# A change to a kernel

A Trainium2 kernel in raw Bass. Each change is traced through the code before it is run; then its result is given, and at the end why.

## The inputs

The reference program's inputs, by name, type and shape:

~~~text
x: float32 [16, 128, 256]
ctx_2048: float32 [16, 128, 256]
mask_BxS2_if1: int32 [16, 128]
L0_attn_W_to_kv: float32 [64, 256]
L0_attn_W_compress: float32 [32, 64]
L0_attn_ln_gamma: float32 [32]
L0_attn_ln_beta: float32 [32]
L0_attn_W_q_comp: float32 [32, 32]
L0_attn_W_kv_comp: float32 [64, 32]
L0_attn_W_comp2lat: float32 [64, 32]
L0_attn_W_out_res: float32 [256, 64]
L0_attn_b_out_res: float32 [256]
L0_xattn_w_q: float32 [256, 256]
L0_xattn_w_k: float32 [64, 256]
L0_xattn_w_v: float32 [64, 256]
L0_xattn_w_o: float32 [256, 256]
L0_xattn_b_o: float32 [256]
L0_ffn_gate_weight: float32 [32, 256]
L0_ffn_gate_up_proj: float32 [32, 192, 256]
L0_ffn_down_proj: float32 [32, 256, 96]
~~~

## The kernel

This version passes the check below. Parts that the changes do not touch are left out, as marked.

~~~python
import itertools
import concourse.bass as bass
from concourse import mybir
from contextlib import ExitStack
NB, P, D = 16, 128, 256
KC = D // P
NE, NI, TOP = 32, 96, 8
SENT = 7
NG, HG, HD = 8, 4, 8
GD = NG * HD
DL, DC = 64, 32
QR = GD // 2
CR = 3 * QR
KR = CR + 1
MR = KR + NG
BIG = 1e30
EPS = 1e-5
KEEP = 0.8
H = 64
VW = 66
VP = P + 16
NTOK = NB * P
SLOTS = NTOK // P
NFULL = NTOK * SENT // P
# ... lines 25 to 31 stand in the diff
NLATE = NBLK - NA
DUMMY = NE * (SLOTS + 1)
REG = SLOTS + 1
ROW = D + NE + TOP + 1
PITCH = 304
NRING = 5
# ... lines 38 to 44 stand in the diff
C1 = 3 * P + 4 * DC + NG
C2 = P + NE + NE + NFULL + SLOTS + NE + 4 + TOP + NB + 1
PERIOD = 18.74
AT = {
    "PE": {"r4": -3.9, "r6": 0.5, "r7": 3.5, "kv": 5.8, "r8": 6.8, "r9": 7.9, "r11": 9.9, "r12": 11.9, "kT": 11.0, "r13": 15.3,
           "wqs": 16, "r15": 18.5, "r16": 20.4, "r17": 23.7, "r17b": 25.7, "mx0": 27.1, "mx1": 27.7, "mx2": 28.4, "mx3": 29.2, "mx4": 30.1, "mx5": 31,
           "c": 32.9, "sm": 34.4, "s0": 34.5, "s1": 35.6, "s2": 36.1, "s3": 36.6, "s4": 36.8, "s5": 37.6, "pv0": 38.9, "pv1": 40.2,
           "vt": 43.5, "oT": 46.6, "wo": 50.8, "xT": 56.9, "lg": 58.0, "rk": 62.9, "la1": 74.5 + (SEEN - 1) * PERIOD,
           "la2": 80 + (SEEN - 1) * PERIOD, "la3": 86.2 + (SEEN - 1) * PERIOD},
    "ACT": {"mk": -7, "r7": 5.7, "kv": 6.3, "r8": 7.3, "r10": 8.2, "r11": 9.3, "r12": 12, "kT": 11.5, "r15": 18.9, "r16": 21.4,
           "r17": 24.6, "r17b": 26.4, "c": 33.8, "s0": 34.9, "s1": 36.4, "s2": 37, "s3": 37.6, "s4": 38.1, "s5": 39.4, "pv1": 41.8,
           "oT": 46.9, "xT": 57.8, "g1": 60.1},
    "DVE": {"r1": -17.3, "mi": -9.85, "r4": -3.1, "r5": -1.5, "r6": 1.1, "r7": 4.8, "mk": 6, "kv": 7.6, "r9": 8.6, "r10": 14.1, "r13": 16.1,
           "wqc": 17, "r16": 22.2, "mx0": 27.9, "mx1": 28.6, "mx2": 29.3, "mx3": 30.2, "mx4": 31, "mx5": 31.5,
            "vt": 43.5, "wo": 51.8, "n3": 55.7, "g1": 58.7, "g2": 60.6, "g3": 61.3, "g4": 61.5, "g5": 61.8, "g6": 62.1,
           "po": 62.9, "g7": 64, "g8": 73.7, "g9": 74.2, "g10": 75.2, "g11": 75.4, "g12": 75.6, "g13": 75.8, "la1": 77.4 + (SEEN - 1) * PERIOD,
           "la2": 83 + (SEEN - 1) * PERIOD, "la3": 86.5 + (SEEN - 1) * PERIOD},
    "POOL": {"r1": -12, "r4": -2.2, "r7": 3.9, "r13": 17.4, "kL": 29.5, "r17": 46.3, "wo": 51.5, "xT": 60, "sc0": 74.6, "sc1": 77.4, "sc2": 80.5,
           "sc3": 82.6, "sc4": 84.5, "sc5": 86.4, "sc6": 87.7},
    "SP": {"ldx": -6.0, "ldc": -2.0, "n3": 42.5, **{f"w{n}": 25.0 + 12.0 * n for n in range(10)}}}
ONCE = {"mi", "mk", "wqs", "wqc", "la1", "la2", "la3"} | {f"w{n}" for n in range(10)}
PAIR0, PAIR = 47.1, 3.2
SOON = {"g7": (0, -1.2, 0), **{f"g{n}": (-6, -10.6, -12.5) for n in range(8, 14)}, **{f"sc{k}": (-5, -9.26 + 1.1 * k - (0, 2.8, 5.9, 8, 9.9, 11.8, 13.1)[k], -11 + 1.1 * k - (0, 2.8, 5.9, 8, 9.9, 11.8, 13.1)[k]) for k in range(SENT)}}
END = {
    "PE": {"oT": 46.9, "wo": 50.1, "xT": 53.3, "lg": 56.5, "rk": 59.7},
    "ACT": {"oT": 47.3, "xT": 53.6, "g1": 57},
    "DVE": {"wo": 50.6, "n3": 52.2, "g1": 56.9, "g2": 57.9, "g3": 58, "g4": 58.1, "g5": 58.2, "po": 60.3, "g6": 61, "g7": 61.1},
    "POOL": {"r17": 28.5, "wo": 51.3}}
PAIRS = {
    "PE": {"T0": 41.5, "T1": 41.6, "G0": 45.2, **{f"P{q}": PAIR0 + PAIR * q for q in range(EARLY)}, "cn": 59.8, "pk": 63},
    "ACT": {"xt0": 42, "xt1": 42.1, "th0": 46.6, **{f"P{q}": PAIR0 + 0.4 + PAIR * q for q in range(EARLY)}},
    "DVE": {**{f"me{q}": PAIR0 - 2.7 + PAIR * q for q in range(EARLY + 1)}, "me0": 44.2, **{f"ab{q}": PAIR0 - 0.3 + PAIR * q for q in range(EARLY + 1)}, "ab0": 47,
            "cn": 60.5, "pl": 63.8},
    "POOL": {"st0": 56, "st1": 57.5, "st2": 59, "st3": 60.5, "st4": 65.2},
    "SP": {}}
def when(engine, step, at, b):
    if b == NB - 1 and step in END.get(engine, {}):
        at = END[engine][step]
    elif b >= SEEN and step in SOON:
        at += SOON[step][b - SEEN]
    return at + PERIOD * b
ORDER = {e: [(s, b) for _, s, b in sorted([(when(e, s, at, b), s, b) for s, at in steps.items() for b in range(NB) if s not in ONCE or b == 0]
                                          + [(at + PERIOD * (NB - 1), s, 0) for s, at in PAIRS[e].items()])] for e, steps in AT.items()}
ENDING = [(s, NB - 1) for s in ("oT", "wo", "xT", "lg", "rk")]
READ = {"kv": ("klo", 1), "kT": ("KA", 1), **{f"mx{u}": ("rmax", u + 1) for u in range(6)}, "c": ("Q3c", 2),
        **{f"s{i}": ("e", i + 1) for i in range(6)}, "vt": ("on", 1),
        "oT": ("oT2_sb", 1), "wo": ("x2", 1), "xT": ("xT_sb", 1), "lg": ("eall", 1), "rk": ("pt", 1),
# ... lines 92 to 94 left out
def decoder_kernel(nc, x, xT, ctxT, maskT, wgu, wd, gateT, wtokv, wcompT, woutresT, wc2l, wqkv, gb, bout, bo,
# ... lines 96 to 98 left out
    with ExitStack() as ctx:
# ... lines 100 to 108 left out
        parts = nc.dram_tensor("parts", (NTOK * SENT, D), f32, kind="Internal").ap()
# ... lines 110 to 141 left out
        x2 = sb("x2", [P, NB, D])
        ctx_all = sb("ctx_all", [P, 2 * D])
        ctx_sb = [ctx_all[:, p * D:(p + 1) * D].rearrange("p (k n) -> p k n", k=KC) for p in range(2)]
        mcol = sb("mcol", [P, NB], i32)
        padcol = sb("padcol", [P, NB])
# ... lines 147 to 159 left out
        Q2 = [Q2_all[:, p * 2 * HG * P:(p + 1) * 2 * HG * P].rearrange("p (f a h n) -> p f a h n", f=2, a=2, h=HG) for p in range(2)]
        kN = two("kN", [P, 2, MR + 1], f32r)
        kN3 = [k[:, :, 0:CR].rearrange("p f (t c) -> p f t c", t=3) for k in kN]
        KA_all = sb("KA", [P, 2 * NG * P], f32r)
        KA = [KA_all[:, p * NG * P:(p + 1) * NG * P].rearrange("p (g m) -> p g m", g=NG) for p in range(2)]
        va, vaL = two("va", [P, 2 * VP]), two("vaL", [P, 2 * VP])
        va_g = [v[:, :].rearrange("p (n w) -> p n w", n=2)[:, :, 0:P].rearrange("p n (k c) -> p n k c", c=32) for v in va]
        vaL_g = [v[:, :].rearrange("p (n w) -> p n w", n=2)[:, :, 0:P].rearrange("p n (i k c) -> p n i k c", k=2, c=32) for v in vaL]
        NM = sb("NM", [P, 4, 32])
        PT = sb("PT", [P, NG, HG, P])
        KL = sb("KL", [P, NG * H], f32r)
        VC = sb("VC", [P, 2, HG, P])
        rdx = two("rdx", [P, NG * HG])
        rowb = two("rowb", [P, PITCH])
        nlmax = [one(), one()]
        ev, mr1, mr2 = two("ev", [P, NE + TOP]), sb("mr1", [P, NE + TOP]), sb("mr2", [P, NE + TOP])
        e8, e7, kept, out8, e8k = (sb(n, [P, TOP]) for n in ("e8", "e7", "kept", "out8", "e8k"))
        tot, rtot, ksum, rk = (one() for _ in range(4))
        cum = [sb(f"cum{n}", [P, 2 * TOP]) for n in range(4)]
        M16, Msum = two("M16", [P, NE], bf16), two("Msum", [P, NE], bf16)
        ce0, pt = sb("ce0", [P, NE]), sb("pt", [P, NE])
        idx = two("idx", [P, TOP], i32)
        stack, seen4 = sb("stack", [P, 5 * NE], bf16), sb("seen4", [P, 4 * NE], bf16)
        cc, jnk = sb("cc", [P, 3]), con[:, P:P + 5 * SLOTS].rearrange("p (n s) -> p n s", n=5)
        ge, oh = con[:, P + 5 * SLOTS:P + 5 * SLOTS + NLATE], sb("oh", [P, NLATE])
        begun, old, whole, low, nmine, excl, incl, v2, vr, taken = (one() for _ in range(10))
        NPICK = 2 * NLATE
        pick, pickp = sb("pick", [P, NPICK]), sb("pickp", [P, NE])
        found = pool_a[:, 8 * PITCH:8 * PITCH + NPICK]
        tbl_i = sb("tbl_i", [P, 2 * NBLK + NE], i32)
        tbl_f, mine = sb("tbl_f", [P, NBLK]), sb("mine", [P, NBLK])
        pad = sb("pad", [P, PITCH])
        xblk = [u.rearrange("p (j d) -> p j d", j=2) for u in [pool_a[:, n * 2 * PITCH:(n + 1) * 2 * PITCH] for n in range(4)]
                + [u[:, :, :, :].rearrange("p a t c -> p (a t c)")[:, 0:2 * PITCH].bitcast(f32) for u in qN]]
        flat, room = PT[:, :, :, :].rearrange("p s h n -> p (s h n)"), iter(range(0, 4096, 2 * NI))
        def shared(n):
            return [flat[:, at:at + n] for at in (next(room) for _ in range(2))]
        dst_all = sb("dst_all", [P, 2 * NDST], i32)
        kjnk, ksl, dst = con[:, 3 * P - 4 * TOP:3 * P].rearrange("p (n k) -> p n k", n=4), two("ksl", [P, 2]), [dst_all[:, 2 * n:2 * n + 2] for n in range(NDST)]
        wjnk, wsl = con[:, 3 * P:3 * P + 4 * NE].rearrange("p (a e) -> p a e", a=4), two("wsl", [P, 2])
        th, av, hv = ([u.rearrange("p (j n) -> p j n", j=2) for u in shared(2 * NI)] for _ in range(3))
        xTb = [flat[:, at:at + 2 * D].rearrange("p (j d) -> p j d", j=2) for at in (1536, 2048)]
        yb = [flat[:, at:at + 2 * D].rearrange("p (j d) -> p j d", j=2) for at in (2560, 3072, 3584)] + [wq_sb[:, :, :], ctx_all[:, :].rearrange("p (j d) -> p j d", j=2), sb("yb5", [P, 2, D])[:, :, :]]
        hTb = [VC[0:NI, n, 0:2, :] for n in range(2)]
        spent = wgu_sb[:, :, :, :].rearrange("p k e n -> p (k e n)")
        NFIN = 5
        fin = [pool_a[:, 18 * D - SENT * D:]] + [u[:, 0:SENT * D].bitcast(f32) for u in (KA_all, Q2_all)] + [spent[:, n * SENT * D:(n + 1) * SENT * D] for n in range(2)]
# ... lines 207 to 213 stand in the diff
        END_PS = bank[7][:, :]
        def ring_bank(use, b):
            if (use, b) in ENDING:
                return END_PS
            return RING[TURN[use, b] % NRING]
        PER = dict(Q2=2, Q3c=2, qT=2, mx=6, rmax=6, s=6, e=6, pv=2, cu=4, gu=2, keep=2, mr1=2, e8=2, fsum=4)
        names = ("wsum w_tok w_first w_kv w_small w_more wgu wd setup_v setup_g setup_p folded zw "
                 "cen mv1 xeps c mvc rsc chat chatT chT qkv rc rsn qk v_sb qkT qkT_sb "
                 "ss smax p rden pT pT_sb oT oT_sb o1 x1 mv2 rs2 x1b x1nT x1nT_sb q qh ql qT Q2 "
                 "kv klo va vl kl kT KA pc tokrow pad padded "
                 "mx rmax cT Q3c s e pv vc vt rdx on oT2 oT2_sb wo x2 ve mv3 rs3 x2n "
                 "xT xT_sb lg nlmax eall e8 mr1 M16 rtot cu keep e8k mr2 ce0 rk ce rnk pt p8 idx ms "
                 "tab snap grp cums pick lists "
                 "XT xtc gu th av bv hT hts Y yc w k dst fsum fadd").split()
        S = {n: ctx.enter_context(nc.semaphore("s_" + n)) for n in names}
        def several(name, n):
            S[name] = [ctx.enter_context(nc.semaphore(f"s_{name}{k}")) for k in range(n)]
        for name, n in (("rest", 2), ("x_in", 2), ("xT_in", 2), ("ctx_in", 2), ("sc", 2), ("bl", FEED), ("pr", FEED), ("fin", NFIN), ("out", 4)):
            several(name, n)
        def nth(name, b, k=1):
            return b * PER.get(name, 1) + k
        def landed(b, n=1):
            return 16 * n * (b // 2 + 1)
        def pads(eng, experts):
            for n in experts:
                row = eng.value_load(tbl_i[0:1, 2 * NBLK + n:2 * NBLK + n + 1], min_val=0, max_val=NE * REG * P - P)
                eng.dma_start(rows[bass.ds(row, P), :], pad[:, :]).then_inc(S["padded"], 16)
        def stored(eng, q):
            eng.wait_ge(S["pr"][q % FEED], 32 * (q // FEED) + 16 * BLOCKS[q])
        block = ctx.enter_context(nc.Block())
        def schedule(engine, steps):
            for step, b in ORDER[engine]:
                steps[step](b)
        @block.sync
        def _(sp):
            def small(name, *loads):
                for dst, src in loads:
                    sp.dma_start(dst, src).then_inc(S[name], 16)
            def ldx_both(b):
                sp.dma_start(xin[b % 2][:, :], x[b]).then_inc(S["x_in"][b % 2], 16)
                sp.dma_start(xinT[b % 2].rearrange("p (k n) -> p k n", k=KC), xT[b]).then_inc(S["xT_in"][b % 2], 16)
            def ldx(b):
                if b >= 2:
                    sp.wait_ge(S["x1"], nth("x1", b - 2))
                if b != 1:
                    ldx_both(b)
                if b == 0:
                    small("w_first", (con[:, :], con1))
                    small("w_small", (l_outres, woutresT), (l_c2l, wc2l), (gb_sb[:, :], gb))
                    sp.wait_ge(S["zw"], 2)
                    small("w_small", (wqkv_sb[0:DC, :], wqkv), (wback[DC:DC + 1, :], bout))
            def ldc(b):
                if b >= 2:
                    sp.wait_ge(S["kv"], nth("kv", b - 2))
                sp.dma_start(ctx_sb[b % 2][:, :, :], ctxT[b]).then_inc(S["ctx_in"][b % 2], 16)
                if b == 0:
                    small("w_kv", (wkv_sb[:, :, :], wkv))
                    ldx_both(1)
                    small("w_kv", (mcol[:, :], maskT))
                    small("w_more", (wq_sb[:, :, :], wq), (wo_sb[:, :, :], wo), (gate_sb[:, :, :], gateT))
                    small("w_more", (bo_sb[:, :], bo))
                    small("w_more", (cob[:, :], con2))
            def w(n):
                def f(_):
                    if n < 8:
                        k, e = n // 4, n % 4 * 8
                        small("wgu", (wgu_sb[:, k, e:e + 8, :], wgu[:, k, e:e + 8, :]))
                    else:
                        e = (n - 8) * 16
                        small("wd", (wd_sb[:, e:e + 16, :], wd[:, e:e + 16, :]))
                return f
            def n3(b):
                if b == 1:
                    sp.wait_ge(S["pad"], 2)
                    sp.dma_start(rows[NE * REG * P:, :], pad[:, :]).then_inc(S["padded"], 16)
            def store(b):
                sp.wait_ge(S["fadd"], nth("fadd", b))
                sp.dma_start(out[b], total[b % 4]).then_inc(S["out"][b % 4], 16)
            schedule("SP", {"ldx": ldx, "ldc": ldc, "n3": n3, **{f"w{n}": w(n) for n in range(10)}})
            sp.wait_ge(S["lists"], 1)
            for p in range(2):
                sp.wait_ge(S["sc"][p], 16 * SENT * ((SEEN + 1 - p) // 2))
            sp.wait_ge(S["x1b"], NB)
            sp.wait_ge(S["x1nT"], NB)
            kept = []
            for q in range(NPAIR):
                if 2 * q == NA:
                    sp.wait_ge(S["lists"], 4)
                    sp.wait_ge(S["padded"], 16 * (NE + 1))
                    for p in range(2):
                        sp.wait_ge(S["sc"][p], 16 * SENT * NB // 2)
                blk = [sp.value_load(tbl_i[0:1, at:at + 1], min_val=0, max_val=NE * REG) for at in range(NBLK + 2 * q, NBLK + 2 * q + BLOCKS[q])]
                if q == 4:
                    sp.wait_ge(S["qT"], nth("qT", NB - 1, 2))
                if q >= FEED:
                    sp.wait_ge(S["XT"], nth("XT", q - FEED))
                    sp.wait_ge(S["w"], nth("w", q - FEED))
                    sp.wait_ge(S["dst"], nth("dst", q - FEED))
                for j in range(BLOCKS[q]):
                    sp.dma_start(xblk[q % FEED][:, j, 0:ROW], rows[bass.ds(blk[j] * P, P), 0:ROW]).then_inc(S["bl"][q % FEED], 16)
                if q == min(PADS_SP):
                    sp.wait_ge(S["lists"], 3)
                pads(sp, PADS_SP.get(q, ()))
# ... lines 317 to 322 stand in the diff
            for n in range(4):
                sp.wait_ge(S["out"][n], 16 * NB // 4)
        @block.gpsimd
        def _(pool):
            gp = nc.gpsimd
            gp.memset(pad[:, :], 0.0).then_inc(S["pad"], 1)
            gp.memset(wqkv_sb[:, :], 0.0).then_inc(S["zw"], 1)
            gp.memset(wback[:, :], 0.0).then_inc(S["zw"], 1)
            gp.memset(half[:, :], -0.5).then_inc(S["setup_g"], 1)
            gp.memset(eps[:, :], EPS).then_inc(S["setup_g"], 1)
            for p in range(2):
                gp.memset(chT[p][:, :], 0.0).then_inc(S["setup_g"], 1)
                gp.memset(v_sb[p][:, DC:], 1.0).then_inc(S["setup_g"], 1)
            for p in range(2):
                gp.memset(qkT[p][:, :, :], 0.0).then_inc(S["setup_g"], 1)
                gp.memset(oT_sb[p][:, :], 0.0).then_inc(S["setup_g"], 1)
            gp.memset(NM[:, :, :], 1.0).then_inc(S["setup_g"], 1)
            pool.wait_ge(S["setup_g"], 2)
            pool.wait_ge(S["mv1"], 1)
            gp.tensor_scalar(xeps[0][:, :], mv["ln1"][0][:, 1:2], EPS, EPS, ALU.add, ALU.mult).then_inc(S["xeps"], 1)
            for p in range(2):
                gp.memset(va[p][:, :], 0.0).then_inc(S["setup_g"], 1)
                gp.memset(vaL[p][:, :], 0.0).then_inc(S["vl"], 1)
                pool.wait_ge(S["vl"], 3 * p + 1)
                for k in range(2):
                    gp.memset(vaL_g[p][k * H:k * H + H, :, :, k, HD:HD + 1], 1.0).then_inc(S["vl"], 1)
                    pool.wait_ge(S["vl"], 3 * p + 2 + k)
                pool.wait_ge(S["setup_g"], 12 + 4 * p)
                gp.memset(va_g[p][:, :, :, HD:HD + 1], 1.0).then_inc(S["setup_g"], 1)
                gp.memset(ev[p][:, NE:], -5.0).then_inc(S["setup_g"], 1)
                gp.memset(rowb[p][:, ROW:], 0.0).then_inc(S["setup_g"], 1)
            gp.memset(e7[:, SENT:], -5.0).then_inc(S["setup_g"], 1)
            gp.memset(stack[:, 0:NE], 0.0).then_inc(S["setup_g"], 1)
            for c in cum:
                gp.memset(c[:, 0:TOP], 0.0).then_inc(S["setup_g"], 1)
            gp.memset(ones[:, :], 1.0).then_inc(S["setup_g"], 1)
            gp.memset(ones16[:, :], 1.0).then_inc(S["setup_g"], 1)
            gp.memset(Msum[1][:, :], 0.0).then_inc(S["setup_g"], 1)
            steps_done = itertools.count(1)
            def inv_std(ln, sm, sr, b, floor=None):
                pool.wait_ge(S[sm], nth(sm, b))
                gp.tensor_tensor(veps[ln][b % 2][:, :], mv[ln][b % 2][:, 1:2], (floor or eps)[:, :], ALU.add).then_inc(S["ve"], 1)
                pool.wait_ge(S["ve"], next(steps_done))
                gp.tensor_tensor(rstd[ln][b % 2][:, :], veps[ln][b % 2][:, :], half[:, :], ALU.pow).then_inc(S[sr], 1)
            def r1(b):
                if b > 0:
                    pool.wait_ge(S["mv1"], nth("mv1", b))
# ... lines 370 to 391 left out
            def xT(b):
                if b == 0:
                    pool.wait_ge(S["w_more"], 5 * 16)
                if b >= 2:
                    pool.wait_ge(S["sc"][b % 2], landed(b - 2, SENT))
                if b == 0:
                    gp.tensor_copy(pad[:, ROW - 1:ROW], tok8[:, NB:NB + 1]).then_inc(S["pad"], 1)
# ... lines 399 to 409 left out
            def scatter(q):
                pool.wait_ge(S["yc"], nth("yc", q))
                pool.wait_ge(S["dst"], nth("dst", q))
                for j in range(BLOCKS[q]):
                    gp.indirect_dma_start(out=parts, out_offset=bass.IndirectOffsetOnAxis(ap=dst[q % NDST][:, j:j + 1], axis=0),
                                          in_=yb[q % FEED][:, j, :], in_offset=None, bounds_check=NTOK * SENT - 1, oob_is_err=False).then_inc(S["pr"][q % FEED], 16)
            schedule("POOL", {"kL": kL, "r1": r1, "r4": r4, "r7": r7, "r13": r13, "r17": r17, "wo": wo_, "xT": xT, **{f"sc{k}": sc(k) for k in range(SENT)},
# ... lines 417 to 420 left out
        def _(act):
# ... lines 422 to 499 left out
                    last.then_inc(S["Q3c"], 1)
            def s_(i):
                def f(b):
                    act.wait_ge(S["s"], nth("s", b, i + 1))
                    if b > 0 and i % 3 == 0:
                        act.wait_ge(S["pv"], nth("pv", b - 1, i // 3 + 1))
                    ac.activation(PT[:, i, :, :].rearrange("p h n -> p (h n)"), ring_bank(f"s{i}", b)[:, :], ACT.Exp,
                                  scale=float(HD) ** -0.5).then_inc(S["e"], 1)
                return f
            def pv(b):
                act.wait_ge(S["pv"], nth("pv", b, 2))
                if b >= 2:
                    act.wait_ge(S["vt"], nth("vt", b - 2))
                copy(VC[:, b % 2, :, :].rearrange("p h n -> p (h n)"), V_PS[:, :]).then_inc(S["vc"], 1)
            def oT_(b):
                act.wait_ge(S["oT2"], nth("oT2", b))
                copy(oT2[b % 2][:, :], ring_bank("oT", b)[:, 0:D]).then_inc(S["oT2_sb"], 1)
            def xT(b):
                act.wait_ge(S["xT"], nth("xT", b))
                copy(xTs[b % 2][:, :], ring_bank("xT", b)[:, 0:D]).then_inc(S["xT_sb"], 1)
            def g1(b):
                if b == 0:
                    act.wait_ge(S["setup_g"], 19)
                act.wait_ge(S["nlmax"], nth("nlmax", b))
                ac.activation(ev[b % 2][:, 0:NE], ring_bank("lg", b)[:, 0:NE], ACT.Exp, bias=nlmax[b % 2][:, :]).then_inc(S["eall"], 1)
            def xt(q):
                act.wait_ge(S["XT"], nth("XT", q))
                if q >= 2:
                    act.wait_ge(S["gu"], nth("gu", q - 2, 2))
                copy(xTb[q % 2][:, 0:BLOCKS[q], :], XT_PS[q % 2][:, 0:BLOCKS[q] * D].rearrange("p (j d) -> p j d", d=D)).then_inc(S["xtc"], 1)
            def tanh(q):
                act.wait_ge(S["gu"], nth("gu", q, BLOCKS[q]))
                if q >= 2:
                    act.wait_ge(S["av"], nth("av", q - 2))
                ac.activation(th[q % 2][:, 0:BLOCKS[q], :], GU_PS[q % 2][:, 0:4 * NI].rearrange("p (j n) -> p j n", j=2)[:, 0:BLOCKS[q], 0:NI], ACT.Tanh, scale=0.5).then_inc(S["th"], 1)
            def hts(q):
                act.wait_ge(S["hT"], nth("hT", q))
                if q >= 2:
                    act.wait_ge(S["Y"], nth("Y", q - 2))
                copy(hTb[q % 2][:, 0:BLOCKS[q], :], HT_PS[q][0:NI, 0:BLOCKS[q] * P].rearrange("p (j n) -> p j n", n=P)).then_inc(S["hts"], 1)
            def yc(q):
                act.wait_ge(S["Y"], nth("Y", q))
                if q >= FEED:
                    stored(act, q - FEED)
                copy(yb[q % FEED][:, 0:BLOCKS[q], :], Y_PS[q % 2][:, 0:BLOCKS[q] * D].rearrange("p (j d) -> p j d", d=D)).then_inc(S["yc"], 1)
            def fetch(b):
                epoch = sum(last < b for last in EPOCH)
# ... lines 547 to 562 stand in the diff
                hts(q)
                if q + 1 < NPAIR:
                    tanh(q + 1)
                if q == min(PADS_ACT):
                    act.wait_ge(S["lists"], 3)
                pads(act, PADS_ACT.get(q, ()))
                yc(q)
                if q in FETCH:
                    fetch(FETCH[q])
            schedule("ACT", {"xt0": lambda _: xt(0), "xt1": lambda _: xt(1), "th0": lambda _: tanh(0), **{f"P{q}": lambda _, q=q: pair(q) for q in range(EARLY)},
                      "mk": mk, "r7": r7, "r8": r8, "r10": r10, "r11": r11, "r12": r12, "r15": r15, "r16": r16, "r17": q_rows(0), "r17b": q_rows(1),
                      "kv": kv, "kT": kT, "c": c, **{f"s{i}": s_(i) for i in range(6)}, "pv1": pv,
# ... lines 575 to 582 stand in the diff
            def stats(ln, src, sm, b):
                v.bn_stats(st[ln][b % 2][:, :], src)
                dve.drain()
                v.bn_aggr(mv[ln][b % 2][:, :], st[ln][b % 2][:, :]).then_inc(S[sm], 1)
            def normal(ln, o, src, b):
                return v.tensor_scalar(o, src, mv[ln][b % 2][:, 0:1], rstd[ln][b % 2][:, :], ALU.subtract, ALU.mult)
            dve.wait_ge(S["w_tok"], 2 * 16)
            v.reduce_sum(l_sum, l_tokv, AX).then_inc(S["cen"], 1)
            dve.wait_ge(S["cen"], 1)
            v.scalar_tensor_tensor(l_cent, l_sum.to_broadcast([DL, D]), -1.0 / D, l_tokv, ALU.mult, ALU.add).then_inc(S["cen"], 1)
            def mi(_):
                dve.wait_ge(S["w_small"], 5 * 16)
                v.tensor_tensor(l_outres, l_outres, l_tokv, ALU.add).then_inc(S["setup_v"], 1)
                dve.wait_ge(S["w_first"], 16)
                v.tensor_scalar(nident[:, :], ident, -BIG, None, ALU.mult).then_inc(S["setup_v"], 1)
                v.tensor_copy(identr[:, :], ident).then_inc(S["setup_v"], 1)
                v.tensor_copy(causalr[:, :], causal).then_inc(S["setup_v"], 1)
                v.tensor_copy(causTr[:, :], causalT)
                for p in range(2):
                    v.tensor_scalar(kN[p][:, :, KR:MR], ident[:, 0:2 * NG].rearrange("p (f g) -> p f g", f=2), 0.0, 1.0, ALU.mult, ALU.add)
                v.tensor_copy(causHr[0:H, :], causal[0:H, 0:H])
                v.tensor_copy(causHr[H:P, :], causal[H:P, H:P])
                v.tensor_copy(causLr[0:H, :], causalT[0:H, 0:H])
                v.tensor_copy(causLr[H:P, :], causalT[H:P, H:P]).then_inc(S["setup_v"], 1)
            def mk(_):
                dve.wait_ge(S["w_kv"], 2 * 16)
                v.tensor_scalar(padcol[:, :], mcol[:, :], 0.0, -BIG, ALU.is_equal, ALU.mult).then_inc(S["pc"], 1)
            def r1(b):
                dve.wait_ge(S["x_in"][b % 2], landed(b))
                stats("ln1", xin[b % 2][:, :], "mv1", b)
            def r4(b):
                dve.wait_ge(S["c"], nth("c", b))
                stats("lnc", R_PS[b % 2][:, 0:DC], "mvc", b)
            def r5(b):
                dve.wait_ge(S["rsc"], nth("rsc", b))
                normal("lnc", chat[b % 2][:, :], R_PS[b % 2][:, 0:DC], b).then_inc(S["chat"], 1)
            def r6(b):
                if b == 0:
                    dve.wait_ge(S["setup_g"], 6)
                dve.wait_ge(S["chatT"], nth("chatT", b))
                v.tensor_scalar(chT[b % 2][0:DC, :], R_PS[b % 2][0:DC, 0:P], gb_sb[:, 0:1], gb_sb[:, 1:2], ALU.mult, ALU.add).then_inc(S["chT"], 1)
            def r7(b):
                dve.wait_ge(S["qkv"], nth("qkv", b))
                v.tensor_tensor(rope_c[b % 2][:, :], R_PS[b % 2][:, 0:2 * DC], cos, ALU.mult).then_inc(S["rc"], 1)
                v.tensor_tensor(rope_s[b % 2][:, :], R_PS[b % 2][:, 2 * DC:4 * DC], sin, ALU.mult).then_inc(S["rsn"], 1)
            def r9(b):
                dve.wait_ge(S["ss"], nth("ss", b))
# ... lines 630 to 684 left out
            def n3(b):
                dve.wait_ge(S["rs3"], nth("rs3", b))
                if b >= 2:
                    dve.wait_ge(S["sc"][b % 2], landed(b - 2, SENT))
# ... lines 689 to 696 left out
            def g2(b):
# ... lines 698 to 702 left out
                v.tensor_copy(e7[:, 0:SENT], e8[:, 0:SENT]).then_inc(S["e8"], 1)
# ... lines 704 to 712 left out
            def g5(b):
# ... lines 714 to 719 left out
                if b in EPOCH or b + 1 == SEEN:
# ... lines 721 to 724 left out
                    else:
                        g = EPOCH.index(b)
# ... lines 727 to 733 left out
            def g9(b):
                dve.wait_ge(S["cu"], nth("cu", b, 4))
                v.scalar_tensor_tensor(kept[:, :], cum[3][:, TOP - 1:2 * TOP - 1], KEEP, e8[:, :], ALU.is_lt, ALU.mult,
                                       accum_out=ksum[:, :]).then_inc(S["keep"], 1)
                v.tensor_scalar(out8[:, :], cum[3][:, TOP - 1:2 * TOP - 1], KEEP, -5.0, ALU.is_ge, ALU.mult).then_inc(S["keep"], 1)
            def g10(b):
                dve.wait_ge(S["keep"], nth("keep", b, 2))
                v.tensor_tensor(e8k[:, :], out8[:, :], kept[:, :], ALU.add).then_inc(S["e8k"], 1)
# ... lines 742 to 752 left out
            def po(b):
                dve.wait_ge(S["rnk"], nth("rnk", b))
                if b == NB - 1:
# ... lines 756 to 800 left out
            def late_read(q):
# ... lines 802 to 805 left out
                elif q == LATE[1]:
                    dve.wait_ge(S["tab"], 7)
                    dve.wait_ge(S["hts"], nth("hts", q))
                    v.tensor_copy(found[:, :], HT_PS[q][:, 2 * P:2 * P + NPICK]).then_inc(S["cums"], 1)
            def late_list(q):
                if q == LATE[0]:
                    dve.wait_ge(S["cums"], 6)
                    dve.wait_ge(S["grp"], 13)
                    v.tensor_tensor(incl[:, :], excl[:, :], nmine[:, :], ALU.add).then_inc(S["cums"], 1)
                    v.scalar_tensor_tensor(v2[:, :], low[:, :], eblk, excl[:, :], ALU.add, ALU.subtract).then_inc(S["cums"], 1)
                    chosen(NLATE)
                    dve.wait_ge(S["cums"], 9)
                    v.scalar_tensor_tensor(oh[:, :], iota_i[:, 0:NLATE], incl[:, :], ge[:, :], ALU.is_lt, ALU.mult).then_inc(S["cums"], 1)
                    dve.wait_ge(S["cums"], 10)
                    picked(NLATE)
                elif q == LATE[1]:
                    dve.wait_ge(S["cums"], 11)
                    listed(NA, NLATE, found)
            def meta(q):
                if q == 0:
                    dve.wait_ge(S["lists"], 2)
                dve.wait_ge(S["bl"][q % FEED], 32 * (q // FEED) + 16 * BLOCKS[q])
                if 2 * q == NA:
                    dve.wait_ge(S["lists"], 5)
                if q >= 2:
                    dve.wait_ge(S["bv"], nth("bv", q - 2))
                for j in range(BLOCKS[q]):
                    i = 2 * q + j
                    last = v.scalar_tensor_tensor(wjnk[:, 2 * (q % 2) + j, :], iota_e, tbl_f[:, i:i + 1], xblk[q % FEED][:, j, D:D + NE], ALU.is_equal, ALU.mult,
                                                  accum_out=wsl[q % 2][:, j:j + 1])
                last.then_inc(S["w"], 1)
                for j in range(BLOCKS[q]):
                    i = 2 * q + j
                    last = v.scalar_tensor_tensor(kjnk[:, 2 * (q % 2) + j, :], xblk[q % FEED][:, j, D + NE:D + NE + TOP], mine[:, i:i + 1], iota_k, ALU.is_equal, ALU.mult,
                                                  accum_out=ksl[q % 2][:, j:j + 1])
                last.then_inc(S["k"], 1)
                dve.wait_ge(S["k"], nth("k", q))
                if q >= NDST:
                    stored(dve, q - NDST)
                v.tensor_tensor(dst[q % NDST][:, 0:BLOCKS[q]], ksl[q % 2][:, 0:BLOCKS[q]], xblk[q % FEED][:, 0:BLOCKS[q], ROW - 1], ALU.add).then_inc(S["dst"], 1)
            def ab(q):
                halves = GU_PS[q % 2][:, 0:4 * NI].rearrange("p (j n) -> p j n", j=2)
                dve.wait_ge(S["th"], nth("th", q))
                v.scalar_tensor_tensor(av[q % 2][:, 0:BLOCKS[q], :], th[q % 2][:, 0:BLOCKS[q], :], 1.0, halves[:, 0:BLOCKS[q], 0:NI], ALU.add, ALU.mult).then_inc(S["av"], 1)
                dve.wait_ge(S["av"], nth("av", q))
                dve.wait_ge(S["w"], nth("w", q))
                if q >= 2:
                    dve.wait_ge(S["hT"], nth("hT", q - 2))
                for j in range(BLOCKS[q]):
                    last = v.scalar_tensor_tensor(hv[q % 2][:, j, :], av[q % 2][:, j, :], wsl[q % 2][:, j:j + 1], halves[:, j, NI:2 * NI], ALU.mult, ALU.mult)
# ... lines 856 to 862 stand in the diff
            def other_sums(b):
                f = fin[place(b)]
                if b >= 4:
                    dve.wait_ge(S["out"][b % 4], 16 * (b // 4))
                dve.wait_ge(S["fsum"], nth("fsum", b, 2))
                v.tensor_tensor(total[b % 4], two_rows[:, 0:D], two_rows[:, D:], ALU.add).then_inc(S["fsum"], 1)
                dve.wait_ge(S["fsum"], nth("fsum", b, 3))
                v.tensor_tensor(total[b % 4], total[b % 4], f[:, 6 * D:], ALU.add).then_inc(S["fsum"], 1)
                dve.wait_ge(S["fsum"], nth("fsum", b, 4))
                v.tensor_tensor(total[b % 4], total[b % 4], x2[:, b, :], ALU.add).then_inc(S["fadd"], 1)
            def cn(_):
                dve.wait_ge(S["tab"], 4)
                v.tensor_scalar(cc[:, 0:2], END_PS[:, 64:66], float(P - 1), None, ALU.add).then_inc(S["grp"], 1)
                dve.wait_ge(S["grp"], 8)
                v.tensor_tensor(vr[:, :], cc[:, 0:1], erow, ALU.add).then_inc(S["grp"], 1)
                blocks_up_to(begun, 3, 0)
                blocks_up_to(old, 4, 1)
                dve.wait_ge(S["grp"], 11)
                v.tensor_scalar(pickp[:, :], diag, vr[:, :], None, ALU.mult).then_inc(S["pick"], 1)
                v.scalar_tensor_tensor(nmine[:, :], begun[:, :], old[:, :], taken[:, :], ALU.subtract, ALU.subtract).then_inc(S["grp"], 1)
                v.tensor_tensor(low[:, :], old[:, :], taken[:, :], ALU.add).then_inc(S["grp"], 1)
            def pl(_):
                dve.wait_ge(S["tab"], 5)
                v.tensor_copy(tbl_i[:, 2 * NBLK:], END_PS[:, 96:96 + NE]).then_inc(S["lists"], 1)
            schedule("DVE", {"la1": la1, "la2": la2, "la3": la3, "mi": mi, "mk": mk, "r1": r1, "r4": r4, "r5": r5, "r6": r6, "r7": r7, "r9": r9, "r10": r10, "r13": r13, "wqc": wq_centred, "r16": r16,
                      "kv": kv, **{f"mx{u}": mx(u) for u in range(6)}, "vt": on, "wo": wo_, "n3": n3,
                      "g1": g1, "g2": g2, "g3": g3, "g4": g4, "g5": g5, **{f"g{6 + n}": sums(n) for n in range(3)}, "g9": g9, "g10": g10, "g11": g11,
# ... lines 890 to 896 stand in the diff
                v.tensor_tensor(two_rows[:, 0:D], two_rows[:, 0:D], two_rows[:, D:], ALU.add).then_inc(S["fsum"], 1)
                dve.wait_ge(S["fsum"], so_far + 2)
# ... lines 899 to 905 stand in the diff
                dve.wait_ge(S["fsum"], so_far + 5)
                v.tensor_tensor(total[b % 4], total[b % 4], f[:, 6 * D:], ALU.add).then_inc(S["fadd"], 1)
            summed = []
            for q in range(EARLY, NPAIR):
                if EARLY < q + 1 < NPAIR:
                    meta(q + 1)
                late_read(q)
                if EARLY < q + 1 < NPAIR:
                    ab(q + 1)
                late_list(q)
                if q - 3 in FETCH:
                    first_sums(FETCH[q - 3])
                if q - 4 in FETCH:
# ... lines 919 to 929 stand in the diff
            pe.wait_ge(S["cen"], 2)
            for k in range(KC):
                last = t.matmul(V_PS[:, k * DC:(k + 1) * DC], l_cent[:, k * P:(k + 1) * P], l_comp, start=True, stop=True)
            last.then_inc(S["setup_p"], 1)
            def halves(o, src):
                for k in range(KC):
                    last = t.transpose(o[:, k * P:(k + 1) * P], src[:, k * P:(k + 1) * P], ident)
                return last
            def product(o, xT, w):
                for k in range(KC):
                    last = t.matmul(o, xT[:, k * P:(k + 1) * P], w[:, k, :], start=k == 0, stop=k == KC - 1)
                return last
            def ring(use, b):
                if (use, b) in ENDING:
                    if use == "oT":
                        vacated(4)
                    return END_PS
                n = TURN[use, b]
                if n >= NRING:
                    step, of = USES[n - NRING]
                    name, k = READ[step]
                    pe.wait_ge(S[name], nth(name, of, k))
                return RING[n % NRING]
            def r4(b):
                if b == 0:
                    pe.wait_ge(S["folded"], 1)
                elif b >= 2:
                    pe.wait_ge(S["Q2"], nth("Q2", b - 2, 2))
                pe.wait_ge(S["xT_in"][b % 2], landed(b))
                product(R_PS[b % 2][:, 0:DC], xinT[b % 2], wc).then_inc(S["c"], 1)
                if b == 0:
                    pe.wait_ge(S["setup_v"], 5)
                    t.matmul(V_PS[0:DC, 0:D], l_c2l, l_outres, start=True, stop=True).then_inc(S["setup_p"], 1)
            def r6(b):
                if b == 0:
                    pe.wait_ge(S["w_first"], 16)
                pe.wait_ge(S["chat"], nth("chat", b))
                t.transpose(R_PS[b % 2][0:DC, 0:P], chat[b % 2][:, :], ident).then_inc(S["chatT"], 1)
            def r7(b):
                if b == 0:
                    pe.wait_ge(S["w_small"], 5 * 16)
                pe.wait_ge(S["chT"], nth("chT", b))
                t.matmul(R_PS[b % 2][:, 0:5 * DC], chT[b % 2][:, :], wqkv_sb[:, :], start=True, stop=True).then_inc(S["qkv"], 1)
            def r8(b):
                pe.wait_ge(S["qk"], nth("qk", b))
                pe.wait_ge(S["v_sb"], nth("v_sb", b))
                for a in range(2):
# ... lines 977 to 1152 left out
            def T_(q):
                pe.wait_ge(S["bl"][q % FEED], 32 * (q // FEED) + 16 * BLOCKS[q])
                if q >= 2:
                    pe.wait_ge(S["xtc"], nth("xtc", q - 2))
                for j in range(BLOCKS[q]):
                    for k in range(KC):
                        last = t.transpose(XT_PS[q % 2][:, j * D + k * P:j * D + (k + 1) * P], xblk[q % FEED][:, j, k * P:(k + 1) * P], ident)
# ... lines 1160 to 1169 left out
            def late(q):
# ... lines 1171 to 1174 left out
                elif q == LATE[1]:
# ... lines 1176 to 1185 left out
            def gu(q, j):
                i = 2 * q + j
                if j == 0:
# ... lines 1189 to 1191 left out
                    elif q == 0:
                        pe.wait_ge(S["vc"], nth("vc", NB - 1))
# ... lines 1194 to 1199 left out
            def hT_(q):
# ... lines 1201 to 1203 left out
                elif q <= EARLY + 1:
                    pe.wait_ge(S["hts"], nth("hts", q - 1))
                elif q == EARLY + 2:
# ... lines 1207 to 1255 left out
def shape_constants(np):
# ... lines 1257 to 1283 left out
    d[:, at + 4 + TOP:] = (np.arange(NB + 1)[None, :] * P + p[:, None]) * SENT
    return c, d
def kernel(**inputs):
# ... lines 1287 to 1298 left out
    arrays = {
        "x": a["x"],
        "xT": a["x"].transpose(0, 2, 1).reshape(NB, KC, P, P).transpose(0, 2, 1, 3),
        "ctxT": a["ctx_2048"].transpose(0, 2, 1).reshape(NB, KC, P, P).transpose(0, 2, 1, 3),
# ... lines 1303 to 1323 left out
    out = nc.dram_tensor("out_d", (NB, P, D), mb.dt.float32, kind="ExternalOutput").ap()
# ... lines 1325 to 1327 left out
~~~

## The check

Each version is built for the chip and then run in the instruction-level simulator with its race detector on. The run must end, and the outputs must be finite and agree with the reference within bounds. A version can fail by a data race, a semaphore race, a deadlock, NaN or inf, wrong values, a read of memory that it has not written, or a refusal by the build. The simulator fills memory that was never written with NaN and refuses most reads of bytes that still belong to an earlier tile. The race detector takes semaphore waits and drains, with what follows from them, as order. Queue order serves between TensorE's matmuls and transposes, except in the row-tile case below; on another engine it does not order a compute instruction's write after an earlier compute instruction's read, whatever the distance. It also counts as data races, when nothing orders them, two engines on one PSUM bank and 32-partition quadrant, reads included; two matmuls from different row tiles of one tiling mode into one bank and quadrant; and two Pool instructions in which different Q7 cores both read or both write the same 16 partitions, the cores being counted from each operand's start partition. A wait on an engine's compute instruction covers its earlier compute instructions. Most reads of SBUF or PSUM bytes last written under another tensor's name are refused, padding included.

## Change 1, to the kernel above

~~~diff
--- before.py
+++ after.py
@@ -25,7 +25,7 @@
 NBLK = NFULL + NE
 NPAIR = NBLK // 2
 BLOCKS = [2] * (NPAIR - 1) + [1]
-EPOCH = (5, 10, 13, 15)
+EPOCH = (5, 11, 14, 15)
 SEEN = 13
 NA = 56
 EARLY = 5
@@ -38,7 +38,7 @@
 PADS_ACT = {q: (q - 6,) for q in range(6, 21)}
 PADS_SP = {12: (15, 16), **{q: (q + 4,) for q in range(13, 28)}}
 DONE = [(max(NA + NE, SENT * (last + 1) + NE) + 1) // 2 for last in EPOCH]
-FETCH = {**{45 + 2 * b: b for b in range(6)}, **{57 + 2 * b: 6 + b for b in range(5)}, **{67 + 2 * b: 11 + b for b in range(3)}}
+FETCH = {**{45 + 2 * b: b for b in range(6)}, 58: 6, 60: 7, 62: 8, 63: 9, 65: 10, 67: 11}
 LATE = (6, 8)
 FEED = 6
 NDST = 8
@@ -207,7 +207,7 @@
         total = [wo_sb[:, 0, :], wo_sb[:, 1, :]] + [VC[:, n, 2:4, :].rearrange("p h n -> p (h n)") for n in range(2)]
         two_rows = sb("two_rows", [P, 2 * D])[:, :]
         def place(b):
-            return b % 3 if b < NB - 2 else 3 + b - (NB - 2)
+            return b % 3 if b < NB - 1 else 3
         bank = [ctx.enter_context(nc.psum_tensor(f"bank{n}", [P, 512], f32)) for n in range(8)]
         R_PS, V_PS, RING = bank[0:2], bank[2], bank[3:8]
         XT_PS, GU_PS, HT_PS, Y_PS = bank[0:2], bank[2:4], [bank[4 if q <= EARLY or q % 2 == 0 else 7] for q in range(NPAIR)], bank[5:7]
@@ -317,6 +317,15 @@
                 if q - 11 in FETCH:
                     store(FETCH[q - 11])
                     kept.append(FETCH[q - 11])
+            for q in range(DONE[2] - FEED, DONE[2]):
+                stored(sp, q)
+            for b in range(EPOCH[1] + 1, NB - 1):
+                for done in range(b - 2):
+                    if done not in kept:
+                        store(done)
+                        kept.append(done)
+                sp.wait_ge(S["fsum"], nth("fsum", b - 3, 4))
+                sp.dma_start(fin[place(b)], parts[b * P * SENT:(b + 1) * P * SENT, :].rearrange("(p k) d -> p (k d)", k=SENT)).then_inc(S["fin"][place(b)], 16)
             for b in range(NB):
                 if b not in kept:
                     store(b)
@@ -547,16 +556,16 @@
                 if b == 0 or EPOCH[epoch - 1] == b - 1:
                     for q in range(DONE[epoch] - FEED, DONE[epoch]):
                         stored(act, q)
-                if 3 <= b < NB - 2:
+                if 3 <= b < NB - 1:
                     act.wait_ge(S["fsum"], nth("fsum", b - 3, 4))
-                elif b >= NB - 2:
+                elif b == NB - 1:
                     act.wait_ge(S["Y"], nth("Y", NPAIR - 1))
                 part = parts[b * P * SENT:(b + 1) * P * SENT, :].rearrange("(p k) d -> p (k d)", k=SENT)
-                if b < NB - 2:
+                if b < NB - 1:
                     act.dma_start(fin[place(b)], part).then_inc(S["fin"][place(b)], 16)
                 else:
                     act.dma_start(fin[place(b)][:, 0:4 * D], part[:, 0:4 * D]).then_inc(S["fin"][place(b)], 16)
-                    act.dma_start(fin[place(b)][:, 4 * D:], part[:, 4 * D:]).then_inc(S["rest"][b - (NB - 2)], 16)
+                    act.dma_start(fin[place(b)][:, 4 * D:], part[:, 4 * D:]).then_inc(S["rest"][0], 16)
             def pair(q):
                 if q + 2 < NPAIR:
                     xt(q + 2)
@@ -575,8 +584,7 @@
                       "oT": oT_, "xT": xT, "g1": g1})
             for q in range(EARLY, NPAIR):
                 pair(q)
-            for b in range(NB - 2, NB):
-                fetch(b)
+            fetch(NB - 1)
         @block.vector
         def _(dve):
             v = nc.vector
@@ -856,7 +864,7 @@
                 last.then_inc(S["bv"], 1)
             def first_sums(b):
                 f = fin[place(b)]
-                dve.wait_ge(S["fin"][place(b)], 16 * (b // 3 + 1 if b < NB - 2 else 1))
+                dve.wait_ge(S["fin"][place(b)], 16 * (b // 3 + 1))
                 v.tensor_tensor(two_rows, f[:, 0:2 * D], f[:, 2 * D:4 * D], ALU.add).then_inc(S["fsum"], 1)
                 dve.wait_ge(S["fsum"], nth("fsum", b, 1))
                 v.tensor_tensor(two_rows, two_rows, f[:, 4 * D:6 * D], ALU.add).then_inc(S["fsum"], 1)
@@ -890,7 +898,7 @@
                       "g12": g12, "g13": g13, "po": po, "cn": cn, "pl": pl,
                              **{f"me{q}": lambda _, q=q: meta(q) for q in range(EARLY + 1)}, **{f"ab{q}": lambda _, q=q: ab(q) for q in range(EARLY + 1)}})
             def last_sums(b):
-                f, so_far = fin[place(b)], nth("fsum", NB - 2, 5 * (b - (NB - 2)))
+                f, so_far = fin[place(b)], nth("fsum", NB - 1, 0)
                 dve.wait_ge(S["fin"][place(b)], 16)
                 v.tensor_tensor(two_rows, f[:, 0:2 * D], f[:, 2 * D:4 * D], ALU.add).then_inc(S["fsum"], 1)
                 dve.wait_ge(S["fsum"], so_far + 1)
@@ -899,7 +907,7 @@
                 dve.wait_ge(S["out"][b % 4], 16 * (b // 4))
                 v.tensor_tensor(total[b % 4], two_rows[:, 0:D], x2[:, b, :], ALU.add).then_inc(S["fsum"], 1)
                 dve.wait_ge(S["fsum"], so_far + 3)
-                dve.wait_ge(S["rest"][b - (NB - 2)], 16)
+                dve.wait_ge(S["rest"][0], 16)
                 v.tensor_tensor(total[b % 4], total[b % 4], f[:, 4 * D:5 * D], ALU.add).then_inc(S["fsum"], 1)
                 dve.wait_ge(S["fsum"], so_far + 4)
                 v.tensor_tensor(total[b % 4], total[b % 4], f[:, 5 * D:6 * D], ALU.add).then_inc(S["fsum"], 1)
@@ -919,11 +927,10 @@
                     other_sums(FETCH[q - 4])
                     summed.append(FETCH[q - 4])
             for b in range(NB):
-                if b not in summed and b < NB - 2:
+                if b not in summed and b < NB - 1:
                     first_sums(b)
                     other_sums(b)
-            for b in range(NB - 2, NB):
-                last_sums(b)
+            last_sums(NB - 1)
         @block.tensor
         def _(pe):
             t = nc.tensor
~~~

### Trace

**Step 1. The hunks.**
- `EPOCH` goes from (5, 10, 13, 15) to (5, 11, 14, 15). It sets `DONE`, the snapshot steps in g5 and the epoch in `fetch`.
- `FETCH` keeps pairs 45 to 55 for batches 0 to 5. It then has 58: 6, 60: 7, 62: 8, 63: 9, 65: 10, 67: 11. It steers ACT fetches, DVE sums (q-3 and q-4) and SP stores (q-11).
- `place` puts batches 0 to 14 on `fin[b % 3]` and batch 15 on `fin[3]`.
- SP gains waits on `pr`, stores, and fetches of batches 12 to 14.
- `fetch` treats only batch 15 as special, with `rest[0]`. The ACT tail fetches 15 only.
- `first_sums` waits on `fin` at `16 * (b // 3 + 1)`.
- `last_sums` has `so_far` from NB-1 and uses `rest[0]`.
- The DVE tail sums everything not yet summed below 15, then runs `last_sums(15)`.

**Step 2. Constants.** NFULL = 2048·7/128 = 112, NBLK = 144, NPAIR = 72 and NA = 56. The new `DONE` values are: last 5 gives max(88, 74), hence 44; last 11 gives 116, hence 58; last 14 gives 137, hence 69; last 15 gives 144, hence 72. `fetch(6)` stands after `yc(58)` and waits for pairs 52 to 57, which are already issued. `fetch(0)` at q=45 waits for pairs 38 to 43. Each fetch follows its epoch's last pair in program order.

**Step 3. Snapshots.** `if b in EPOCH or b + 1 == SEEN` now fires at 5, 11, 12, 14 and 15, against 5, 10, 12, 13 and 15. Three snapshots still precede the lists made after batch 12, and two follow. The index `EPOCH.index(b)` stays within 0 to 3. The bodies at 721-733 and the readers are left out, so the slot contents cannot be checked; the counts agree.

**Step 4. SP's pr waits.** `stored(sp, q)` runs for q = 63 to 68. For q=63 it needs pr[3] ≥ 32·10+32 = 352, the total of pairs 3, 9, ..., 63. Can pair 69's increments stand in for 63's? `yc(69)` first runs `stored(act, 63)`, and `scatter(69)` waits for that yc. No increment of 69 therefore precedes 352, and this closes.

**Step 5. SP's fetches.** For b=12, stores for 0 to 9 are issued, then `fsum` ≥ nth(9, 4) = 40 is awaited, then `fin[0]` is written. In `other_sums(9)` the read of `f[:, 6 * D:]` is the instruction that raises `fsum` to 40, so the overwrite is guarded. The b=13 fetch waits for 44 and b=14 for 48. `fin[0]` receives batches 0, 3, 6, 9 and 12, and `first_sums(12)` wants 16·5 = 80; the thresholds match. ACT issues `fin[0]` up to batch 9 and SP issues batch 12 only after batch 9 is summed, so increments from the two issuers do not mix.

**Step 6. DVE order of the sums.** The loop reads

`if q - 3 in FETCH: first_sums(FETCH[q - 3])` and then `if q - 4 in FETCH: other_sums(FETCH[q - 4])`.

With keys two apart, first and other fall on alternate pairs. For the new keys:
- first_sums: batches 0 to 5 at q = 48, 50, ..., 58; batch 6 at 61, 7 at 63, 8 at 65, 9 at 66, 10 at 68, 11 at 70.
- other_sums: batches 0 to 5 at q = 49, ..., 59; batch 6 at 62, 7 at 64, 8 at 66, 9 at 67, 10 at 69, 11 at 71.

At q=66 both conditions hold: 63 is a key (batch 9) and 62 is a key (batch 8). Does the order matter?

**Step 7. Values of fsum at q=66.** `PER` gives fsum four increments a batch. `first_sums` makes two and `other_sums` makes two, then `fadd`. After `other_sums(7)` at q=64 the value is 32. `first_sums(8)` at q=65 adds 1, waits for nth(8, 1) = 33, and adds 1, giving 34.

At q=66 `first_sums(9)` comes first. Its wait on fin[0] ≥ 16·4 = 64 is met: `fetch(9)` stands in ACT's pair 63 and needs fsum ≥ nth(6, 4) = 28, already reached. It issues `v.tensor_tensor(two_rows, f[:, 0:2 * D], ...)`, which raises fsum to 35. It then executes `dve.wait_ge(S["fsum"], nth("fsum", b, 1))` with b=9, which needs 37.

The missing two increments belong to `other_sums(8)`, later in the same DVE stream. The printed increments of `fsum` are all on DVE, in the three sum functions; ACT and SP only wait for it. DVE therefore stops at 35 against 37 on every schedule.

**Step 8. Could something earlier break first?** The first write of `first_sums(9)` also overwrites batch 8's partial sum in `two_rows` before `other_sums(8)` reads it. That would be a wrong value, but the stream never gets to that reader. Is the overwrite itself a race against the last instruction of `first_sums(8)`, which reads and writes `two_rows`? Between them `meta(67)` issues DVE instructions and waits for `S["k"]`, whose increment comes from a later DVE instruction and so covers the earlier ones. It is ordered.

**Step 9. What the stop does to the others.** DVE never finishes `late_read(67)`, `meta(68)` or `ab(68)`. Pool's `scatter(68)` lacks its `dst`, PE lacks the later hv, and ACT stalls behind them. SP's fetch of batch 12 waits for fsum 40. None of them raises fsum, so nothing releases DVE.

**Step 10. Remaining places.** `last_sums(15)` has so_far = nth(15, 0) = 60, equal to fifteen batches of four. `rest[0]` receives one 16, and its wait is 16. `fin[3]` has a single batch. The tail for 12 to 14 would run first then other in turn. These agree among themselves.

**Step 11. Weighing.** The adjacent keys 62 and 63 place `first_sums(9)` before `other_sums(8)`, and a counted self-wait on DVE then asks for 37 with 35 available. This is certain on any schedule. The snapshot code left out is only a possible concern. The forecast is a hang with DVE waiting on `fsum`.

Verdict before the run: it deadlocks (chance of passing: 3 in 100).

### Result

The version deadlocked.

~~~text
DeadlockException: Deadlock detected!
simulate(): machine quiescent with 6 timeline(s) still parked — deadlock:
  Core 0: DVE waits for an instruction of its own.
  Core 0: DVE is stuck at I-9376 (TensorTensor, kernel.py:870): s_fsum (Sem219) is 35 and must be >= 37. DVE I-9376 (TensorTensor, kernel.py:870) would add 1, but DVE is stuck at it; 29 more instructions would add to it.
  Core 0: PE is stuck at I-17003 (EventSemaphore, just before kernel.py:1221): s_bv (Sem211) is 68 and must be >= 69. DVE I-9399 (TensorScalarPtr, kernel.py:863) would add 1, but comes 15 instructions after I-9376, where DVE is stuck; 3 more instructions would add to it.
  Core 0: PL is stuck at I-4330 (EventSemaphore, just before kernel.py:423): s_yc (Sem215) is 68 and must be >= 69. ACT I-6456 (Activation, kernel.py:435) would add 1, but comes 8 instructions after I-6444, where ACT is stuck; 3 more instructions would add to it.
  Core 0: ACT is stuck at I-6444 (DMACopy, kernel.py:565): s_fsum (Sem219) is 35 and must be >= 36. DVE I-9376 (TensorTensor, kernel.py:870) would add 1, but DVE is stuck at it; 29 more instructions would add to it.
  Core 0: SP is stuck at I-2911 (EventSemaphore, just before kernel.py:291): s_pr2 (Sem239) is 352 and must be >= 384. PL I-4333 (DMACopy, kernel.py:423) would add 16, but comes 2 instructions after I-4330, where PL is stuck; 1 more instruction would add to it.
~~~

## Trying a fix

Step 7 found this: `s_fsum` 35 against 37 is `first_sums(9)` ahead of `other_sums(8)` at q=66, from keys 62 and 63. A repair must finish the older batch first; swapping the two branches does so and keeps the new `FETCH`.

~~~diff
--- before.py
+++ after.py
@@ -922,9 +922,9 @@
                     ab(q + 1)
                 late_list(q)
-                if q - 3 in FETCH:
-                    first_sums(FETCH[q - 3])
                 if q - 4 in FETCH:
                     other_sums(FETCH[q - 4])
                     summed.append(FETCH[q - 4])
+                if q - 3 in FETCH:
+                    first_sums(FETCH[q - 3])
             for b in range(NB):
                 if b not in summed and b < NB - 1:
~~~

At q=66 `other_sums(8)` raises `fsum` from 34 to 36, which frees ACT's `fetch(11)`; `first_sums(9)` then reaches 37 and 38, and its write of `two_rows` follows a wait that covers the last read. `other_sums(8)` needs `store(4)`, which SP issues at q=64, so no cycle appears. Batches 12 to 14 and their stores also count out. The remaining risk is the snapshot code left out and SP's fetches, which the hang kept from running. Chance of passing: 86 in 100.

The patched version passed the check.

The run confirms that the swap ends the hang and that batches 12 to 15 then complete; the patched version was not run on a chip. The patch cures the fault: it adds no wait and keeps all of the new `FETCH`. It gives up only the old order of the two tests, which matters where both fire, at q=66. SP's fetches and the snapshot steps passed with the rest, but no run tested either alone.

## Why change 1 failed

The deciding rule comes from the code and the message: a wait is unsatisfiable if the increments it lacks lie behind it in its own stream. The kernel before the change had the same two tests, but every key was odd, so they never both fired. A chip would hang too, since the Trainium skill's PSUM page calls the VectorE queue strict FIFO and its page on debugging hangs lists unsatisfiable semaphore waits as a cause (not run).

The trace in hindsight. The forecast was right. Steps 6 and 7 decided it: the trip on which both tests fire is found by hand, and the count that DVE lacks is worked out before the run.

Step 9 is false in "ACT stalls behind them": ACT waits on `fsum` itself, at 35 against 36, in `fetch(11)`, and its missing `yc(68)` is what Pool meets first. Step 9 also names SP's later wait for 40; that wait exists, but SP parks earlier, on `pr` for pair 68, at 352 against 384.

Step 3 rested on left-out snapshot lines. The patched version keeps the new `EPOCH` and passes, which settles that doubt for the simulator. Step 8's overwritten partial sum is absent from the patched version, because `other_sums(8)` now runs first.

To carry over. When a schedule table's spacing changes, list every trip on which two of its offset tests both fire. Then replay the counted semaphore in the order in which the code tests them.
